# A change to a kernel

A Trainium2 kernel in raw Bass. Each change is traced through the code before it is run; then its result is given, and at the end why.

## The inputs

The reference program's inputs, by name, type and shape:

~~~text
x: float32 [1, 256, 256, 128]
L0_conv_mask: float32 [1, 256, 256]
L0_conv_ln_w: float32 [128]
L0_conv_ln_b: float32 [128]
L0_conv_w_tri: float32 [128, 4]
L0_conv_w_q: float32 [128, 128]
L0_conv_w_k: float32 [128, 128]
L0_conv_w_v: float32 [128, 128]
L0_conv_w_g: float32 [128, 128]
L0_conv_b_g: float32 [128]
L0_conv_w_o: float32 [128, 128]
L0_conv_b_o: float32 [128]
L1_conv_in_proj_w: float32 [512, 128]
L1_conv_conv_w: float32 [256, 1, 3, 3]
L1_conv_conv_b: float32 [256]
L1_conv_x_proj_w: float32 [4, 40, 256]
L1_conv_dt_projs_w: float32 [4, 256, 8]
L1_conv_dt_projs_b: float32 [4, 256]
L1_conv_A_logs: float32 [1024, 16]
L1_conv_Ds: float32 [1024]
L1_conv_ln_w: float32 [256]
L1_conv_ln_b: float32 [256]
L1_conv_out_proj_w: float32 [128, 256]
~~~

## The kernel

This version passes the check below. Parts that the changes do not touch are left out, as marked.

~~~python
import math
from contextlib import ExitStack
import concourse.bass as bass
from concourse import mybir
P = 128
ALU = mybir.AluOpType
ACT = mybir.ActivationFunctionType
F32 = mybir.dt.float32
BF16 = mybir.dt.bfloat16
def wait(eng, sem, value):
    if not (isinstance(value, int) and value <= 0):
        eng.wait_ge(sem, value)
def turns(n, h, more=0):
    return (n - h) * 8 + 16 * more
def layer0(nc, T, N):
    HD, NH = 32, 4
    NT = N // P
    x_rows = T["x"][0]
    xnT = nc.dram_tensor("l0_xnT", [N // 2, P, 2 * N], F32, kind="Internal").ap()
    trid = nc.dram_tensor("l0_tri", [NH, N, N], F32, kind="Internal").ap()
    maskd = nc.dram_tensor("l0_mask", [3, N, N], BF16, kind="Internal").ap()
    with ExitStack() as ctx:
        def sb(name, shape, dt=F32):
            return ctx.enter_context(nc.sbuf_tensor(name, shape, dt))
# ... lines 25 to 35 left out
        with ExitStack() as c:
            CH, TOK = 2 * N // P, P
            xin = c.enter_context(nc.sbuf_tensor("xin", [P, 2, TOK, P], F32))
            st = c.enter_context(nc.sbuf_tensor("gst", [P, 32, CH, 6], F32))
            mvg = c.enter_context(nc.sbuf_tensor("mvg", [P, 32, 2], F32))
            dev = c.enter_context(nc.sbuf_tensor("dev", [P, 32], F32))
            std = c.enter_context(nc.sbuf_tensor("std", [P, 32], F32))
            ps = c.enter_context(nc.psum_tensor("ps_stat", [P, 2, 512], F32))
            s_x = [c.enter_context(nc.semaphore(f"s_x0{h}")) for h in range(2)]
            s_w = c.enter_context(nc.semaphore("s_w0"))
            s_red = c.enter_context(nc.semaphore("s_red"))
            s_v = c.enter_context(nc.semaphore("s_v0"))
            s_p = c.enter_context(nc.semaphore("s_p0"))
            s_s = c.enter_context(nc.semaphore("s_s0"))
# ... lines 50 to 52 left out
                def _(sp):
                    for k in range(CH):
                        wait(sp, s_red, k - 1)
                        sp.dma_start(xin[:, k % 2].rearrange("p t c -> p (t c)"), xv[:, k]).then_inc(s_x[k % 2], 16)
                        if k == 0:
                            sp.dma_start(ident0[:], T["ident"]).then_inc(s_w, 16)
                            sp.dma_start(lw[:], T["l0_ln_w"].rearrange("(p o) -> p o", o=1)).then_inc(s_w, 16)
                            sp.dma_start(lb[:], T["l0_ln_b"].rearrange("(p o) -> p o", o=1)).then_inc(s_w, 16)
                    sp.wait_ge(s_w, 48)
# ... lines 62 to 87 left out
                def _(pe):
                    pe.wait_ge(s_v, 1)
                    pe.matmul(ps[:, 0, 0:32], mean_w[:], mvg[:, :, 0], start=True, stop=True).then_inc(s_p, 1)
                    pe.wait_ge(s_v, 4)
                    pe.matmul(ps[:, 1, 0:32], mean_w[:], dev[:], start=True, stop=True).then_inc(s_p, 1)
                @block.scalar
                def _(act):
                    act.wait_ge(s_p, 2)
                    nc.scalar.activation(std[:], ps[:, 1, 0:32], ACT.Sqrt, bias=eps0[:]).then_inc(s_s, 1)
        with ExitStack() as c:
            W2 = 2 * NT
            NP = N // 2
            BUFS = 4
            xt = c.enter_context(nc.sbuf_tensor("xt", [P, BUFS, W2, P], F32))
            xh = c.enter_context(nc.sbuf_tensor("xh", [P, BUFS, W2, P], F32))
            bs = c.enter_context(nc.sbuf_tensor("bs", [P, BUFS, W2, 6], F32))
            mv0 = c.enter_context(nc.sbuf_tensor("mv0", [P, BUFS, W2, 2], F32))
            sd = c.enter_context(nc.sbuf_tensor("sd", [P, BUFS, W2], F32))
            xo = c.enter_context(nc.sbuf_tensor("xo", [P, BUFS, W2 * P], F32))
            tr = c.enter_context(nc.sbuf_tensor("tr", [NH, BUFS, W2 * P], F32))
            wtri = c.enter_context(nc.sbuf_tensor("wtri", [P, NH], F32))
            mk = c.enter_context(nc.sbuf_tensor("mk", [P, NT, N], F32))
            mk1 = c.enter_context(nc.sbuf_tensor("mk1", [P, NT, N], F32))
            mb = c.enter_context(nc.sbuf_tensor("mb", [P, 3, NT, N], BF16))
            pt = c.enter_context(nc.psum_tensor("pt", [P, 2, 512], F32))
            pb = c.enter_context(nc.psum_tensor("pb", [NH, 2, 512], F32))
            s_w = c.enter_context(nc.semaphore("s_wB"))
            s_x = [c.enter_context(nc.semaphore(f"s_xB{h}")) for h in range(BUFS)]
            s_gn = c.enter_context(nc.semaphore("s_gn"))
            s_bn = c.enter_context(nc.semaphore("s_bn"))
            s_sd = c.enter_context(nc.semaphore("s_sd"))
            s_rc = c.enter_context(nc.semaphore("s_rc"))
            s_ln = c.enter_context(nc.semaphore("s_lnB"))
            s_t = c.enter_context(nc.semaphore("s_tB"))
            s_xo = c.enter_context(nc.semaphore("s_xo"))
            s_b = c.enter_context(nc.semaphore("s_bB"))
            s_tr = c.enter_context(nc.semaphore("s_tr"))
            s_so = [c.enter_context(nc.semaphore(f"s_so{h}")) for h in range(BUFS)]
            s_st = [c.enter_context(nc.semaphore(f"s_stB{h}")) for h in range(BUFS)]
            s_m = c.enter_context(nc.semaphore("s_mB"))
            s_mo = c.enter_context(nc.semaphore("s_moB"))
# ... lines 129 to 141 left out
            def dmas(n, h, more=0):
                return (n - h) * 16 // BUFS + 16 * more if isinstance(n, int) else (n - h) * (16 // BUFS) + 16 * more
# ... lines 144 to 148 left out
                    def load(n, h):
                        wait(sp, s_gn, n * 2 - 7)
                        src = x_rows[bass.ds(2 * n, 2)] if not isinstance(n, int) else x_rows[2 * n:2 * n + 2]
                        sp.dma_start(xt[:, h], src.rearrange("r (a p) c -> p (r a) c", p=P)).then_inc(s_x[h], 16)
                    def store_xn(n, h):
                        sp.wait_ge(s_xo, n + 1)
                        sp.dma_start(xnT[n] if isinstance(n, int) else xnT[bass.ds(n, 1)].rearrange("o p t -> (o p) t"), xo[:, h]).then_inc(s_so[h], 16)
                    def store_bias(n, h):
                        sp.wait_ge(s_tr, n + 1)
                        dst = trid[:, bass.ds(2 * n, 2), :] if not isinstance(n, int) else trid[:, 2 * n:2 * n + 2, :]
                        sp.dma_start(dst, tr[:, h].rearrange("h (r n) -> h r n", r=2)).then_inc(s_st[h], 16)
                    def turn(t, h, stages):
                        if not (isinstance(t, int) and t + 2 >= NP):
                            load(t + 2, (h + 2) % BUFS)
                        if "mid" in stages:
                            store_xn(t - 1, (h - 1) % BUFS)
                        if "end" in stages:
                            store_bias(t - 2, (h - 2) % BUFS)
# ... lines 167 to 177 left out
                def _(pool):
                    def turn(n, h, stages):
                        if "new" not in stages:
                            return
                        pool.wait_ge(s_x[h], dmas(n, h, 1))
                        wait(pool, s_t, n - 3)
                        nc.gpsimd.tensor_tensor(xh[:, h], xt[:, h], gmx[:].unsqueeze(1).to_broadcast([P, W2, P]), ALU.subtract).then_inc(s_gn, 1)
                        pool.wait_ge(s_gn, n * 2 + 1)
                        nc.gpsimd.tensor_tensor(xh[:, h], xh[:, h], grx[:].unsqueeze(1).to_broadcast([P, W2, P]), ALU.mult).then_inc(s_gn, 1)
                    pairs(pool, turn)
# ... lines 188 to 257 left out
        with ExitStack() as c:
            def sc(name, shape, dt=F32):
                return c.enter_context(nc.sbuf_tensor(name, shape, dt))
            def sem(name):
                return c.enter_context(nc.semaphore(name))
# ... lines 263 to 288 left out
            banks = c.enter_context(nc.psum_tensor("banks", [P, 8, 512], F32))
# ... lines 290 to 311 left out
            def all_rows(eng, turn):
                turn(0, 0, ("new",))
                turn(1, 1, ("new", "mid"))
                for r in (2, 3, 4):
                    turn(r, r % 2, ("new", "mid", "end"))
                with eng.Fori(2, N // 2 - 1) as i:
                    turn(2 * i + 1, 1, ("new", "mid", "end"))
                    turn(2 * i + 2, 0, ("new", "mid", "end"))
                turn(N - 1, 1, ("new", "mid", "end"))
                turn(N, 0, ("mid", "end"))
                turn(N + 1, 1, ("end",))
# ... lines 323 to 335 left out
                    def load_row(r, h):
                        sp.dma_start(xn[:, h], xnT[bass.ds((r - h) // 2, 1), :, h * N:h * N + N].rearrange("o p t -> (o p) t")).then_inc(s_xn[h], 16)
                        for d in range(NH):
                            sp.dma_start(mrow[HD * d:HD * d + 3, h], maskd[:, bass.ds(r, 1), :].rearrange("q o n -> q (o n)")).then_inc(s_mk[h], 16)
# ... lines 340 to 368 left out
                    def turned(r, h):
                        for d in range(NH):
                            pe.wait_ge(s_ex, r * NH + (d + 1))
                            for k in range(NT):
                                for a in range(NT):
                                    mm = pe.transpose(banks[:, 2 + d, (k * NT + a) * P:(k * NT + a + 1) * P],
                                                      ss[:, h, d, a, k * P:(k + 1) * P], ident0[:])
                            mm.then_inc(s_tf, 1)
                    def sums(r, h, d):
                        if d == 0:
                            wait(pe, s_gs, r)
                            pe.wait_ge(s_ve, r * 2 + 1)
                        pe.wait_ge(s_ta if d % 2 else s_tv, r * 2 + (d // 2 + 1))
                        for k in range(NT):
                            mm = pe.matmul(ps_o[HD * d:HD * d + HD, 0:N], vv[:, h, k, HD * d:HD * d + HD], pT[:, d, k],
                                           start=(k == 0), stop=(k == NT - 1))
                        if d == NH - 1:
                            mm.then_inc(s_o, 1)
# ... lines 387 to 397 left out
                    def turn_factors(r):
                        pe.wait_ge(s_dn, r * 2 + 2)
                        wait(pe, s_xe, r - 1)
                        for a in range(NT):
                            mm = pe.transpose(ps_x[:, a * P:(a + 1) * P], den[:, a].rearrange("p h d -> p (h d)"), ident0[:])
                        mm.then_inc(s_gt, 1)
                    def output(r, h):
                        pe.wait_ge(s_gs, r + 1)
                        pe.wait_ge(s_xr[h], turns(r, h, 1))
                        pe.wait_ge(s_fc, min(r + 2, N) if isinstance(r, int) else r + 2)
                        wait(pe, s_xe, r)
                        for a in range(NT):
                            dst = ps_x[:, N + a * P:N + (a + 1) * P]
                            pe.matmul(dst, wo0[:], goT[:, h, a * P:(a + 1) * P], start=True, stop=False)
                            mm = pe.matmul(dst, xr[:, h, a], ident0[:], start=False, stop=True)
                        mm.then_inc(s_xf, 1)
# ... lines 414 to 471 left out
                    def factors(r, h):
                        dve.wait_ge(s_ex, r * NH + NH)
                        dve.wait_ge(s_ge, r + 1)
                        wait(dve, s_gt, r)
                        nc.vector.scalar_tensor_tensor(out=den[:].rearrange("p a h d -> p (a h) d"),
                                                       in0=ge[:, h].rearrange("p a (h d) -> p (a h) d", h=NH), scalar=1.0,
                                                       in1=se[:, h].rearrange("p a h -> p (a h)").unsqueeze(2).to_broadcast([P, NT * NH, HD]),
                                                       op0=ALU.add, op1=ALU.mult).then_inc(s_dn, 1)
                        dve.wait_ge(s_dn, r * 2 + 1)
                        nc.vector.reciprocal(den[:], den[:]).then_inc(s_dn, 1)
                    def gated(r, h):
                        dve.wait_ge(s_o, r + 1)
                        dve.wait_ge(s_fc, r + 1)
                        wait(dve, s_xf, r - 1)
                        nc.vector.tensor_tensor(goT[:, h], ps_o[:, 0:N], fT[:], ALU.mult).then_inc(s_gs, 1)
# ... lines 487 to 516 left out
                    def minus(r, h, d):
                        dve.wait_ge(s_sm, r * NH + (d + 1))
                        nc.vector.tensor_scalar(nmx[:, h, d], mx[:, h, d], -1.0, None, ALU.mult).then_inc(s_nm, 1)
# ... lines 520 to 533 left out
        with ExitStack() as c:
            RN = 8
            NC = N // RN
            xa = c.enter_context(nc.sbuf_tensor("xa", [P, 2, RN, N], F32))
            xb = c.enter_context(nc.sbuf_tensor("xb", [P, 2, RN, N + 2], F32))
            z = c.enter_context(nc.sbuf_tensor("z", [P, N + 2], F32))
            s_i = c.enter_context(nc.semaphore("s_iN"))
            s_x = [c.enter_context(nc.semaphore(f"s_xN{h}")) for h in range(2)]
            s_n = c.enter_context(nc.semaphore("s_nN"))
            s_o = [c.enter_context(nc.semaphore(f"s_oN{h}")) for h in range(2)]
            s_z = c.enter_context(nc.semaphore("s_zN"))
            def chunks(eng, step):
                step(0, 0)
                step(1, 1)
                with eng.Fori(1, NC // 2) as i:
                    step(2 * i, 0)
                    step(2 * i + 1, 1)
            with nc.Block() as block:
                @block.sync
                def _(sp):
                    sp.wait_ge(s_i, 1)
                    for edge in (0, N + 1):
                        sp.dma_start(T["xgp"][:, edge], z[:]).then_inc(s_z, 16)
                    def step(k, h):
                        wait(sp, s_n, k - 1)
                        sp.dma_start(xa[:, h], T["x1T"][:, bass.ds(RN * k, RN), :]).then_inc(s_x[h], 16)
                    chunks(sp, step)
                    sp.wait_ge(s_z, 32)
                @block.scalar
                def _(act):
                    def step(k, h):
                        act.wait_ge(s_n, k + 1)
                        act.dma_start(T["xgp"][:, bass.ds(RN * k + 1, RN), :], xb[:, h]).then_inc(s_o[h], 16)
                    chunks(act, step)
                    for h in range(2):
                        act.wait_ge(s_o[h], 8 * NC)
                @block.vector
                def _(dve):
                    nc.vector.memset(z[:], 0.0)
                    nc.vector.memset(xb[:], 0.0).then_inc(s_i, 1)
                    dve.wait_ge(s_i, 1)
                    def step(k, h):
                        dve.wait_ge(s_x[h], turns(k, h, 1))
                        wait(dve, s_o[h], turns(k, h))
                        nc.vector.tensor_scalar(xb[:, h, :, 1:N + 1], xa[:, h], gm[:], gs[:], ALU.subtract, ALU.mult).then_inc(s_n, 1)
                    chunks(dve, step)
def layer1(nc, T, H, W):
    NB_ROW = W // 32
    NB = (H // 16) * NB_ROW
    KS = (0, 2, 1, 3)
    TABLES = "natural_log_exp_and_others"
    NST = 16
    UN = 4 * NST
    HB = 4
    PLAIN_ODD = (5, 13)
    C_EVEN = ()
    def turned(v):
        return v % 2 == 1 and v % NST not in PLAIN_ODD
    def c_pool(v):
        return v % 2 == 1 or v % NST in C_EVEN
    def turned_of(v):
        return sum(turned(w) for w in range(v))
    def plain_of(v):
        return v - turned_of(v)
    def c_pool_of(v):
        return sum(c_pool(w) for w in range(v))
    def c_dve_of(v):
        return v - c_pool_of(v)
    def before(of, v, b):
        return (b * 4 + v // NST) * of(NST) + of(v % NST)
    NT, NP, NCP, NCD = turned_of(UN), plain_of(UN), c_pool_of(UN), c_dve_of(UN)
    with ExitStack() as ctx:
        def sb(name, shape, dt=F32):
            return ctx.enter_context(nc.sbuf_tensor(name, shape, dt))
        def sem(name):
            return ctx.enter_context(nc.semaphore(name))
        dA = ctx.enter_context(nc.psum_tensor("dA", [P, 2, 512], F32))
        dbx = ctx.enter_context(nc.psum_tensor("dbx", [P, 2, 512], F32))
        yps = ctx.enter_context(nc.psum_tensor("yps", [P, 4, 256], F32))
        cps = ctx.enter_context(nc.psum_tensor("cps", [P, 512], F32))
        misc = ctx.enter_context(nc.psum_tensor("misc", [P, 512], F32))
# ... lines 615 to 667 left out
        bscr = nc.dram_tensor("l1_bscr", [2, 2 * NST, 512], F32, kind="Internal").ap()
        with ExitStack() as c2:
            def sb2(name, shape, dt=F32):
                return c2.enter_context(nc.sbuf_tensor(name, shape, dt))
# ... lines 672 to 681 left out
            s_ld = c2.enter_context(nc.semaphore("s_ld1"))
            s_ld2 = c2.enter_context(nc.semaphore("s_ld2"))
            s_zero = c2.enter_context(nc.semaphore("s_zero1"))
            s_v = c2.enter_context(nc.semaphore("s_v1"))
            s_scaled = c2.enter_context(nc.semaphore("s_scaled"))
            s_tp = c2.enter_context(nc.semaphore("s_tp1"))
            s_cp = c2.enter_context(nc.semaphore("s_cp1"))
            s_a = c2.enter_context(nc.semaphore("s_a1"))
# ... lines 690 to 702 left out
                        (opw, T["out_proj_w"]),
                        (ident[:], T["ident"]),
                        (pfwd[:], T["pfwd"]),
                        (pbwd[:], T["pbwd"].rearrange("o l q -> l o q")),
                        (selF, T["selc"]),
                    ]
                    for dst, src in loads:
                        sp.dma_start(dst, src, allow_slow_non_contiguous=True).then_inc(s_ld, 16)
                    sp.wait_ge(s_zero, 1)
                    for k in range(4):
                        for f in range(2):
                            sp.dma_start(dpw[:, k, f, 96:104], T["dt_projs_w"][k, f * P:(f + 1) * P, :]).then_inc(s_ld2, 16)
                    sp.wait_ge(s_ld, 16 * 14)
                    sp.wait_ge(s_ld2, 16 * 8)
                @block.vector
                def _(dve):
                    nc.vector.memset(dpw, 0.0).then_inc(s_zero, 1)
                    nc.vector.memset(wx[:], 0.0).then_inc(s_v, 1)
                    nc.vector.memset(zeros[:], 0.0)
                    nc.vector.memset(xdbl[:], 0.0)
                    nc.vector.memset(dA[:], 0.0)
                    nc.vector.memset(dAs[:], 0.0)
                    nc.vector.memset(epsc[:], 1e-5)
                    dve.wait_ge(s_ld, 16 * 14)
                    dve.wait_ge(s_v, 1)
                    for f in range(2):
                        for t in range(9):
                            last = nc.vector.tensor_scalar(tmpw[:, f * 9 + t], win[:, f], cw[:, f, t:t + 1], None, ALU.mult)
                    last.then_inc(s_scaled, 1)
                    nc.vector.tensor_copy(selc[:], selF)
                    nc.vector.tensor_scalar(dtc[:], dtb[:], -1.0, 20.0, ALU.mult, ALU.add)
                    nc.vector.tensor_tensor(dsum[:], dsr[:, 0], dsr[:, 1], ALU.add).then_inc(s_v, 1)
                    dve.wait_ge(s_v, 2)
                    nc.vector.tensor_tensor(dsum[:], dsum[:], dsr[:, 2], ALU.add).then_inc(s_v, 1)
                    dve.wait_ge(s_v, 3)
                    nc.vector.tensor_tensor(dsum[:], dsum[:], dsr[:, 3], ALU.add).then_inc(s_v, 1)
                    nc.vector.tensor_scalar(nident[:], ident[0:96, 0:96], -1.0, None, ALU.mult)
                    dve.wait_ge(s_v, 4)
                    for f in range(2):
                        nc.vector.tensor_scalar(dsd[:, f], ident[:], dsum[:, f:f + 1], None, ALU.mult)
                    dve.wait_ge(s_a, 1)
                    nc.vector.tensor_scalar(aneg[:], a4[:], -1.0, None, ALU.mult)
                    wcf = wconv.rearrange("p f t c -> p (f t) c")
                    for n in range(18):
                        dve.wait_ge(s_tp, n + 1)
                        nc.vector.tensor_copy(wcf[:, n], misc[:, 0:P]).then_inc(s_cp, 1)
                    n = 18
                    for f in range(2):
                        dve.wait_ge(s_tp, n + 1)
                        nc.vector.tensor_copy(wz[:, f], misc[:, 0:P]).then_inc(s_cp, 1)
                        n += 1
                    for k in range(4):
                        for f in range(2):
                            dve.wait_ge(s_tp, n + 1)
                            for r in (0, 32, 64):
                                nc.vector.tensor_copy(wx[:, k, f, r:r + NST], misc[:, 8 + NST:8 + 2 * NST])
                            nc.vector.tensor_copy(wx[:, k, f, 16:32], misc[:, 8:8 + NST])
                            nc.vector.tensor_copy(wx[:, k, f, 96:104], misc[:, 0:8]).then_inc(s_cp, 1)
                            n += 1
                    for k in range(4):
                        for f in range(2):
                            dve.wait_ge(s_tp, n + 1)
                            nc.vector.tensor_copy(wdt[:, k, f], misc[0:104, 0:P]).then_inc(s_cp, 1)
                            n += 1
                    for f in range(2):
                        dve.wait_ge(s_tp, n + 1)
                        nc.vector.tensor_copy(wo[:, f], misc[:, 0:P]).then_inc(s_cp, 1)
                        n += 1
                @block.scalar
                def _(act):
                    act.wait_ge(s_ld, 16 * 14)
                    nc.scalar.activation(a4[:], a4[:], ACT.Exp).then_inc(s_a, 1)
                @block.tensor
                def _(pe):
                    pe.wait_ge(s_ld, 16 * 14)
                    pe.wait_ge(s_ld2, 16 * 8)
                    pe.wait_ge(s_scaled, 1)
                    n = 0
                    srcs = [tmpw[:, t] for t in range(18)] + [win[:, 2], win[:, 3]]
                    srcs += [xpw[:, k, f * P:(f + 1) * P] for k in range(4) for f in range(2)]
                    srcs += [dpw[:, k, f] for k in range(4) for f in range(2)]
                    srcs += [opw[:, f * P:(f + 1) * P] for f in range(2)]
                    for src in srcs:
                        if n:
                            pe.wait_ge(s_cp, n)
                        rows, cols = src.shape[0], src.shape[1]
                        pe.transpose(misc[0:cols, 0:rows], src, ident[0:rows, 0:rows]).then_inc(s_tp, 1)
                        n += 1
        s_dec = sem("s_dec")
        s_inp = sem("s_inp")
        s_scan = sem("s_scan")
        s_hc = sem("s_hc")
        s_hcp = sem("s_hcp")
        s_cld = [sem(f"s_cld{q}") for q in range(2)]
        s_xld = sem("s_xld")
        s_fill = sem("s_fill")
        s_dba = sem("s_dba")
        s_cf = sem("s_cf")
        s_ce = sem("s_ce")
        s_cb = sem("s_cb")
        s_y = sem("s_y")
        s_yout = sem("s_yout")
        s_bst = sem("s_bst")
        s_bld = [sem(f"s_bld{q}") for q in range(2)]
        s_soft = sem("s_soft")
        s_dtu = sem("s_dtu")
        s_mf = sem("s_mf")
        s_me = sem("s_me")
        s_xg = sem("s_xg")
        s_x1 = sem("s_x1")
        s_x1w = sem("s_x1w")
        s_silu = sem("s_silu")
        s_stat = sem("s_stat")
        s_rs = sem("s_rs")
        s_nm = sem("s_nm")
        s_ln = sem("s_ln")
        s_g = sem("s_g")
        s_ot = sem("s_ot")
        XPROJ, DT0, DT1 = (0, 16, 32, 49), (4, 20, 36, 52), (6, 22, 38, 54)
        OUT_AT = 41
        DTU_AT = (9, 25, 41, 57)
        JOBS = {}
        for q in range(4):
            kind = "pre" if q == 3 else "own"
            JOBS[XPROJ[q]] = (kind, "xproj", (q + 1) % 4)
            JOBS[XPROJ[q] + 1] = (kind, "split", (q + 1) % 4, 1)
            JOBS[XPROJ[q] + 2] = (kind, "split", (q + 1) % 4, 2)
            JOBS[DT0[q]] = (kind, "dt", (q + 1) % 4, 0)
            JOBS[DT1[q]] = (kind, "dt", (q + 1) % 4, 1)
        for q, u in enumerate((3, 10)):
            JOBS[u] = ("post", "unpermute", q)
        for q, u in enumerate((19, 35)):
            JOBS[u] = ("post", "turn_back", q)
        JOBS[OUT_AT] = ("post", "out", 0)
        for f, u in enumerate((8, 9)):
            JOBS[u] = ("own", "gate", f)
        TAPS = ((0, 2, 4, 6, 8, 9), (0, 2, 3, 4, 5, 6, 7, 8, 9))
        for f, u in enumerate((11, 24)):
            for t in range(len(TAPS[f]) - 1):
                JOBS[u + t] = ("pre", "conv", f, t)
        for q, u in enumerate((43, 44)):
            JOBS[u] = ("pre", "to_pixels", q)
        for p, u in enumerate((45, 46, 47, 48)):
            JOBS[u] = ("pre", "permute", p)
        SIDE = {}
        for q in range(4):
            kind = "pre" if q == 3 else "own"
            for k, at in enumerate((4, 10, 12)):
                SIDE[16 * q + at] = (kind, (q + 1) % 4, k)
        DS_AT, LN_AT, GATED_AT, SILU_AT = (7, 8, 9, 10), 12, 39, 40
        def fills(job):
            return not (job[1] == "conv" and job[3] < len(TAPS[job[2]]) - 2)
        def order(kinds):
            return [JOBS[u] for u in sorted(JOBS) if JOBS[u][0] in kinds and fills(JOBS[u])]
        PRE = order(("pre",))
        FIRST, FULL = order(("pre", "own")), order(("pre", "own", "post"))
        LAST = order(("own", "post"))
        POST = order(("post",))
        class Phase:
            def __init__(self, kinds, jobs, b, before):
                self.kinds, self.jobs, self.b, self.before = kinds, jobs, b, before
            def misc(self, job):
                return self.before + self.jobs.index(job) + 1
            def has(self, job):
                return job is not None and job[0] in self.kinds
        def phases(eng, emit):
            n = len(PRE)
            emit(Phase(("pre", "own"), FIRST, 0, n))
            n += len(FIRST)
            if NB > 2:
                with eng.Fori(1, NB - 1) as b:
                    emit(Phase(("pre", "own", "post"), FULL, b, (b - 1) * len(FULL) + n))
            n += (NB - 2) * len(FULL)
            emit(Phase(("own", "post"), LAST, NB - 1, n))
            return n + len(LAST)
        PRO = Phase(("pre",), PRE, -1, 0)
        pre_slots = [u for u in sorted(JOBS) if JOBS[u][0] == "pre"]
        post_slots = [u for u in sorted(JOBS) if JOBS[u][0] == "post"]
        xgp = T["xgp"]
        x1d = T["x1T"]
        outd = T["out"]
        def row0(b):
            return b // NB_ROW * 8 if not isinstance(b, int) else (b // NB_ROW) * 8
        def col0(b):
            return b % NB_ROW * 32
        with nc.Block() as block:
            @block.sync
            def _(sp):
                def load_xg(b):
                    for s in range(2):
                        for q in range(2):
                            sp.dma_start(xg[:, s, 5 * q:5 * q + 5, :],
                                         xgp[:, bass.ds(row0(b) + (s * (H // 2) + 5 * q), 5), bass.ds(col0(b), 34)]).then_inc(s_xg, 16)
                def load_x1(b):
                    for s in range(2):
                        sp.dma_start(x1[:, s], x1d[:, bass.ds(row0(b) + s * (H // 2), 8), bass.ds(col0(b), 32)]).then_inc(s_x1, 16)
                def write_b(ph, step, b):
                    n = b * 4 + step
                    sp.wait_ge(s_me, ph.misc(("own" if step else "pre", "xproj", step)))
                    sp.dma_start(bscr[step % 2], xdbl[0:32, step % 2, :]).then_inc(s_bst, 16)
                    sp.wait_ge(s_bst, n * 16 + 16)
                def load_b(q, b):
                    step = q // 2
                    if not (isinstance(b, int) and 8 * b + q < 2):
                        sp.wait_ge(s_inp, before(plain_of, 8 * q - 9, b))
                    sp.dma_start(bb[:, q % 2], bscr[step % 2, NST + 8 * (q % 2):NST + 8 * (q % 2) + 8:2].partition_broadcast(P)).then_inc(s_bld[q % 2], 16)
                def load_c(q, b):
                    step = q // 2
                    if not (isinstance(b, int) and 8 * b + q < 2):
                        sp.wait_ge(s_hcp, before(c_pool_of, 8 * q - 8, b))
                    sp.dma_start(cc[:, q % 2], bscr[step % 2, 8 * (q % 2) + 1:8 * (q % 2) + 8:2].partition_broadcast(P)).then_inc(s_cld[q % 2], 16)
                def load_x(step, b):
                    n = b * 4 + step
                    if not (isinstance(n, int) and n < 1):
                        last = max(PLAIN_ODD + C_EVEN)
                        sp.wait_ge(s_hcp, before(c_pool_of, 16 * step - 16 + last + 1 + last % 2, b))
                    rows = [NST + st for st in PLAIN_ODD] + list(C_EVEN)
                    for k, row in enumerate(rows):
                        sp.dma_start(bx[:, k], bscr[step % 2, row].partition_broadcast(P)).then_inc(s_xld, 16)
                def store(b):
                    for s in range(2):
                        for w in range(4):
                            dst = outd[0, bass.ds(row0(b) + s * (H // 2), 8), bass.ds(col0(b) + 8 * w, 8), :]
                            sp.dma_start(dst, outt[64 * s:64 * s + 64, w, :]).then_inc(s_ot, 16)
                sp.sem_inc(s_ot, 16)
                load_xg(0)
                write_b(PRO, 0, 0)
                load_x(0, 0)
                for q in range(2):
                    load_b(q, 0)
                    load_c(q, 0)
                def body(ph):
                    b = ph.b
                    if "post" in ph.kinds:
                        load_x1(b - 1)
                    write_b(ph, 1, b)
                    load_b(2, b)
                    load_c(2, b)
                    if "pre" in ph.kinds:
                        sp.wait_ge(s_mf, ph.misc(("own", "gate", 1)))
                        load_xg(b + 1)
                    load_b(3, b)
                    load_x(1, b)
                    load_c(3, b)
                    write_b(ph, 2, b)
                    load_b(4, b)
                    load_c(4, b)
                    load_b(5, b)
                    load_x(2, b)
                    load_c(5, b)
                    write_b(ph, 3, b)
                    load_b(6, b)
                    load_c(6, b)
                    if "post" in ph.kinds:
                        sp.wait_ge(s_me, ph.misc(("post", "out", 0)))
                        store(b - 1)
                    load_b(7, b)
                    load_x(3, b)
                    load_c(7, b)
                    if "pre" in ph.kinds:
                        write_b(ph, 0, b + 1)
                        load_b(0, b + 1)
                        load_c(0, b + 1)
                        load_b(1, b + 1)
                        load_x(0, b + 1)
                        load_c(1, b + 1)
                phases(sp, body)
                load_x1(NB - 1)
                sp.wait_ge(s_me, len(PRE) + len(FIRST) + (NB - 2) * len(FULL) + len(LAST) + len(POST))
                store(NB - 1)
                sp.wait_ge(s_ot, 16 * 8 * NB + 16)
            @block.tensor
            def _(pe):
                def job(ph, j, b):
                    kind, what = j[0], j[1]
                    if what == "conv" and j[3] > 0:
                        pass
                    else:
                        n = ph.misc(j if fills(j) else ("pre", "conv", j[2], len(TAPS[j[2]]) - 2)) - 1
                        if not (isinstance(n, int) and n == 0):
                            pe.wait_ge(s_me, n)
                    if what == "conv":
                        f, slot = j[2], j[3]
                        if f == 0 and slot == 0:
                            pe.wait_ge(s_xg, b * 64 + 64)
                        for t in range(TAPS[f][slot], TAPS[f][slot + 1]):
                            dy, dx = t // 3, t % 3
                            mm = pe.matmul(misc[:, :], wconv[:, f, t], xg[:, :, dy:dy + 8, dx:dx + 32],
                                           start=(t == 0), stop=(t == 8))
                        if t == 8:
                            mm.then_inc(s_mf, 1)
                    elif what == "to_pixels":
                        q = j[2]
                        pe.wait_ge(s_silu, b + 1)
                        for p in range(2):
                            for f in range(2):
                                mm = pe.transpose(misc[:, (2 * p + f) * P:(2 * p + f + 1) * P], xc[:, f, 2 * q + p], ident[:])
                        mm.then_inc(s_mf, 1)
                    elif what == "permute":
                        p = j[2]
                        for f in range(2):
                            mm = pe.matmul(misc[:, f * 256:f * 256 + 256], xcT[:, p, f * P:(f + 1) * P], pfwd[:], start=True, stop=True)
                        mm.then_inc(s_mf, 1)
                    elif what == "xproj":
                        step = j[2]
                        for f in range(2):
                            mm = pe.matmul(misc[0:104, :], wx[:, KS[step], f], xs[:, KS[step] % 2, f],
                                           start=(f == 0), stop=(f == 1))
                        mm.then_inc(s_mf, 1)
                    elif what == "dt":
                        step, f = j[2], j[3]
                        pe.matmul(misc[:, :], wdt[:, KS[step], f], xdbl[0:104, step % 2], start=True, stop=True).then_inc(s_mf, 1)
                    elif what == "gate":
                        pe.matmul(misc[:, :], wz[:, j[2]], xg[:, :, 1:9, 1:33], start=True, stop=True).then_inc(s_mf, 1)
                    elif what == "split":
                        pe.matmul(misc[0:96, :], nident[:], part[:, j[2] % 2], start=False, stop=True,
                                  skip_group_check=True).then_inc(s_mf, 1)
                    elif what == "unpermute":
                        q = j[2]
                        pe.wait_ge(s_yout, b * 4 + 4)
                        for p in range(2):
                            for o in range(2):
                                mm = pe.matmul(misc[:, p * 256:p * 256 + 256], pbwd[:, o], yT[:, 2 * q + p, o * 256:o * 256 + 256],
                                               start=(o == 0), stop=(o == 1))
                        mm.then_inc(s_mf, 1)
                    elif what == "turn_back":
                        q = j[2]
                        if q == 0:
                            pe.wait_ge(s_ln, b + 1)
                        for f in range(2):
                            for p in range(2):
                                mm = pe.transpose(misc[:, (2 * f + p) * P:(2 * f + p + 1) * P], yp[:, 2 * q + p, f * P:(f + 1) * P], ident[:])
                        mm.then_inc(s_mf, 1)
                    elif what == "out":
                        pe.wait_ge(s_g, b + 1)
                        pe.wait_ge(s_x1w, b + 1)
                        for p in range(4):
                            dst = misc[:, p * P:(p + 1) * P]
                            for f in range(2):
                                pe.matmul(dst, g[:, f, p * P:(p + 1) * P], wo[:, f], start=(f == 0), stop=False)
                            mm = pe.matmul(dst, x1w[:, p * P:(p + 1) * P], ident[:], start=False, stop=True)
                        mm.then_inc(s_mf, 1)
                def spread_c(ph, u):
                    step = u // NST
                    if u % NST == 0:
                        pe.wait_ge(s_me, ph.misc(("own" if step else "pre", "split", step, 2)))
                    pe.matmul(cps[:, :], selc[:, u % NST], part[:, u // NST % 2], start=True, stop=True).then_inc(s_cb, 1)
                def side(step, k, b):
                    n = b * 4 + step
                    if k == 0:
                        for p in range(4):
                            mm = pe.transpose(cps[:, p * P:(p + 1) * P], xdbl[:, step % 2, p * P:(p + 1) * P], ident[:])
                    else:
                        if k == 1:
                            pe.wait_ge(s_dtu, n + 1)
                        for p in range(2):
                            for f in range(2):
                                at = (2 * (k - 1) + p) * P
                                mm = pe.transpose(cps[:, (2 * p + f) * P:(2 * p + f + 1) * P], dtu[:, step % 2, f, at:at + P], ident[:])
                    mm.then_inc(s_cf, 1)
                def fill(v, b):
                    pe.wait_ge(s_dba, b * NT + (turned_of(v) + 1))
                    wait(pe, s_scan, b * UN + (v - 1))
                    for p in range(4):
                        for f in range(2):
                            mm = pe.transpose(dbx[:, f, p * P:(p + 1) * P], dbT[:, turned_of(v) % 2, p, f * P:(f + 1) * P], ident[:])
                    mm.then_inc(s_fill, 1)
                def total(u, b):
                    if c_pool(u):
                        pe.wait_ge(s_hcp, b * NCP + (c_pool_of(u) + 1))
                    else:
                        pe.wait_ge(s_hc, b * NCD + (c_dve_of(u) + 1))
                    first = u % 32 == 0
                    for p in range(4):
                        if first and p % 2 == 0 and (u or not (isinstance(b, int) and b == 0)):
                            pe.wait_ge(s_yout, b * 4 + (2 if u else 0) - 1 + p // 2)
                        for f in range(2):
                            mm = pe.matmul(yps[:, p, f * P:(f + 1) * P], hc[:, u % HB, f * 512 + p * P:f * 512 + (p + 1) * P],
                                           ident[:], is_transpose=True, start=first and p % 2 == 0 and f == 0,
                                           stop=(u % 32 == 31), skip_group_check=True)
                    mm.then_inc(s_y, 1)
                    if u in DS_AT:
                        p = DS_AT.index(u)
                        for f in range(2):
                            pe.matmul(yps[:, p, f * P:(f + 1) * P], xs[:, 0, f, p * P:(p + 1) * P], dsd[:, f],
                                      start=False, stop=False, skip_group_check=True)
                def at(ph, kind):
                    return {"pre": ph.b + 1, "own": ph.b, "post": ph.b - 1}[kind]
                def job_of(ph, u):
                    j = JOBS.get(u)
                    if ph.has(j):
                        job(ph, j, at(ph, j[0]))
                for u in pre_slots:
                    job(PRO, JOBS[u], 0)
                for k in range(3):
                    if k:
                        pe.wait_ge(s_ce, k)
                    side(0, k, 0)
                pe.wait_ge(s_ce, 3)
                spread_c(PRO, 0)
                fill(1, 0)
                def body(ph):
                    b = ph.b
                    last = "pre" not in ph.kinds
                    for u in range(0, UN, 2):
                        if turned(u + 3) and u + 3 < UN:
                            fill(u + 3, b)
                        elif u + 3 > UN and not last:
                            fill(u + 3 - UN, b + 1)
                        if u:
                            total(u - 1, b)
                        elif not (isinstance(b, int) and b == 0):
                            total(UN - 1, b - 1)
                        if not c_pool(u):
                            pe.wait_ge(s_hc, b * NCD + (c_dve_of(u) + 1))
                        c = SIDE.get(u)
                        if ph.has(c):
                            side(c[1], c[2], at(ph, c[0]))
                        job_of(ph, u)
                        total(u, b)
                        if ph.has(c):
                            pe.wait_ge(s_ce, (at(ph, c[0]) * 4 + c[1]) * 3 + (c[2] + 1))
                        if u + 2 < UN and not c_pool(u + 2):
                            spread_c(ph, u + 2)
                        elif u + 2 == UN and not last:
                            spread_c(ph, 0)
                        job_of(ph, u + 1)
                n = phases(pe, body)
                total(UN - 1, NB - 1)
                for u in post_slots:
                    job(Phase(("post",), POST, NB, n), JOBS[u], NB - 1)
            @block.scalar
            def _(act):
                def take(ph, j, b):
# ... lines 1137 to 1157 left out
                    elif what == "xproj":
                        n = b * 4 + j[2]
                        wait(act, s_bst, n * 16 - 16)
                        nc.scalar.copy(xdbl[0:104, j[2] % 2], misc[0:104, :])
                        wait(act, s_cb, n * (NCD // 4) - NCD // 4)
# ... lines 1163 to 1182 left out
                def silus(ph, conv, gate, b):
                    nc.scalar.preload_act_table(ACT.Silu)
                    act.wait_ge(s_me, ph.misc(("pre", "conv", 1, len(TAPS[1]) - 2) if conv else ("own", "gate", 1)))
                    if gate:
                        wait(act, s_g, b)
                        last = nc.scalar.activation(sz[:], zraw[:], ACT.Silu)
                    if conv:
                        last = nc.scalar.activation(xc[:], xc[:], ACT.Silu)
                    last.then_inc(s_silu, 1)
                    nc.scalar.preload_act_table_set(TABLES)
                def rstd_of(b):
                    act.wait_ge(s_stat, b * 2 + 2)
                    nc.scalar.activation(rstd[:], mv[:, :, 1], ACT.Ln, bias=epsc[:]).then_inc(s_rs, 1)
                    act.wait_ge(s_rs, b * 2 + 1)
                    nc.scalar.activation(rstd[:], rstd[:], ACT.Exp, scale=-0.5).then_inc(s_rs, 1)
                def ln_apply(b):
                    act.wait_ge(s_nm, b * 2 + 2)
                    for p in range(4):
                        last = nc.scalar.activation(yp[:, p], yp[:, p], ACT.Identity, bias=nmr[:, p:p + 1], scale=rstd[:, p:p + 1])
                    last.then_inc(s_ln, 1)
# ... lines 1203 to 1221 left out
                def side(step, k, b):
                    n = b * 4 + step
                    act.wait_ge(s_cf, n * 3 + (k + 1))
                    if k == 0:
                        nc.scalar.copy(bT[:, step % 2], cps[:].rearrange("p (w n) -> p w n", w=4)[:, :, NST:2 * NST]).then_inc(s_ce, 1)
                    else:
                        nc.scalar.copy(dtuT[:, step % 2, 2 * k - 2:2 * k], cps[:].rearrange("p (w c) -> p w c", w=2)).then_inc(s_ce, 1)
                def scale(v, b, blocks):
                    step, st = v // NST, v % NST
                    if st == 1:
                        act.wait_ge(s_ce, (b * 4 + step) * 3 + (2 + blocks[-1] // 2))
                    if blocks[0] == 0:
                        wait(act, s_fill, b * NT + (turned_of(v) - 1))
                    for p in blocks:
                        last = nc.scalar.mul(dbT[:, turned_of(v) % 2, p], dtuT[:, step % 2, p], bT[:, step % 2, p, st:st + 1])
                    if blocks[-1] == 3:
                        last.then_inc(s_dba, 1)
                def residual(b):
                    act.wait_ge(s_x1, b * 32 + 32)
                    nc.scalar.copy(x1w.rearrange("p (w r x) -> p r w x", w=4, x=8),
                                   x1[:].rearrange("p s y (w x) -> p (s y) w x", x=8)).then_inc(s_x1w, 1)
                def order_out(o, b):
                    act.wait_ge(s_y, b * UN + 32 * (o + 1))
                    for h in range(2):
                        nc.scalar.copy(yT[:, 2 * h:2 * h + 2, 256 * o:256 * o + 256],
                                       yps[:, 2 * h:2 * h + 2]).then_inc(s_yout, 1)
# ... lines 1248 to 1258 left out
                def take_of(ph, u):
                    j = JOBS.get(u)
                    if ph.has(j):
                        take(ph, j, {"pre": ph.b + 1, "own": ph.b, "post": ph.b - 1}[j[0]])
                def body(ph):
                    b = ph.b
                    last = "pre" not in ph.kinds
                    for u in range(0, UN, 2):
                        if u + 2 < UN:
                            decay(ph, u + 2, b)
                        elif not last:
                            decay(ph, 0, b + 1)
                        take_of(ph, u - 1)
                        if u + 3 < UN:
                            decay(ph, u + 3, b)
                        elif not last:
                            decay(ph, 1, b + 1)
                        if u == SILU_AT:
                            silus(ph, not last, True, b)
                        c = SIDE.get(u)
                        v, at = (u + 5, b) if u + 5 < UN else (u + 5 - UN, b + 1)
                        scaled = turned(v) and (u + 5 < UN or not last)
                        if scaled:
                            scale(v, at, (0, 1))
                            if not (ph.has(c) and c[2] == 2):
                                scale(v, at, (2, 3))
                        if ph.has(c):
                            side(c[1], c[2], b + 1 if c[0] == "pre" else b)
                            if scaled and c[2] == 2:
                                scale(v, at, (2, 3))
                        if u == 0 and "post" in ph.kinds:
                            order_out(1, b - 1)
                        if u == 32:
                            order_out(0, b)
                        take_of(ph, u)
                        if "post" in ph.kinds:
                            if u == LN_AT + 2:
                                rstd_of(b - 1)
                            if u == LN_AT + 4:
                                ln_apply(b - 1)
                            if u == LN_AT + 16:
                                residual(b - 1)
# ... lines 1301 to 1311 left out
                def softplus(step, f, b):
                    n = b * 4 + step
                    dve.wait_ge(s_soft, n * 6 + (3 * f + 3))
                    if f == 0:
                        wait(dve, s_dtu, n - 1)
                    nc.vector.scalar_tensor_tensor(out=dtv[:, step % 2, f], in0=misc[:], scalar=dtb[:, KS[step], f:f + 1], in1=vab[:, f],
                                                   op0=ALU.add, op1=ALU.max).then_inc(s_me, 1)
# ... lines 1319 to 1335 left out
                def times_c(v, b):
                    dve.wait_ge(s_scan, b * UN + (v + 1))
                    dve.wait_ge(s_cb, b * NCD + (c_dve_of(v) + 1))
                    wait(dve, s_y, b * UN + (v + 1 - HB))
                    nc.vector.tensor_tensor(hc[:, v % HB].rearrange("p (f c) -> p f c", f=2),
                                            hst[:, v % 4].rearrange("p (f c) -> p f c", f=2),
                                            cps[:].unsqueeze(1).to_broadcast([P, 2, 512]), ALU.mult).then_inc(s_hc, 1)
                def ln_stats(ph, b):
                    dve.wait_ge(s_me, ph.misc(("post", "unpermute", 1)))
                    for p in range(4):
                        last = nc.vector.bn_stats(bst[:, p], yp[:, p])
                    last.then_inc(s_stat, 1)
                    dve.wait_ge(s_stat, b * 2 + 1)
                    nc.vector.memset(held[:], 0.0)
                    for p in range(4):
                        last = nc.vector.bn_aggr(mv[:, p], bst[:, p])
                    last.then_inc(s_stat, 1)
# ... lines 1353 to 1355 left out
                def body(ph):
                    b = ph.b
                    last = "pre" not in ph.kinds
                    for u in range(UN):
                        if u + 1 < UN:
                            scan(u + 1, b)
                        elif not last:
                            scan(0, b + 1)
                        if not c_pool(u):
                            times_c(u, b)
                        j = JOBS.get(u - 2)
                        if ph.has(j) and j[1] == "dt":
                            softplus(j[2], j[3], b + 1 if j[0] == "pre" else b)
                        if "post" in ph.kinds and u == LN_AT:
                            ln_stats(ph, b - 1)
# ... lines 1371 to 1402 left out
                def ln_shift(b):
                    pool.wait_ge(s_rs, b * 2 + 2)
                    nc.gpsimd.tensor_tensor(nmr[:], mv[:, :, 0], rstd[:], ALU.mult).then_inc(s_nm, 1)
                    pool.wait_ge(s_nm, b * 2 + 1)
                    nc.gpsimd.tensor_tensor(nmr[:], zeros[:, 0:4], nmr[:], ALU.subtract).then_inc(s_nm, 1)
                def dtu_of(ph, step, b):
                    pool.wait_ge(s_me, ph.misc(("own" if step else "pre", "dt", step, 1)))
                    nc.gpsimd.tensor_tensor(dtu[:, step % 2], dtv[:, step % 2], xs[:, KS[step] % 2], ALU.mult).then_inc(s_dtu, 1)
                def gated(ph, b):
                    pool.wait_ge(s_me, ph.misc(("post", "turn_back", 1)))
                    nc.gpsimd.tensor_tensor(g[:], g[:], sz[:].rearrange("p f w c -> p f (w c)"), ALU.mult).then_inc(s_g, 1)
# ... lines 1414 to 1416 left out
                def body(ph):
                    b = ph.b
                    last = "pre" not in ph.kinds
                    for u in range(0, UN, 2):
                        if c_pool(u):
                            times_c(u, b)
                            times_c(u + 1, b)
                        for v in (u + 4, u + 5):
                            if v % 2 == 0 or v % NST in PLAIN_ODD:
                                if v < UN:
                                    inputs(v, b)
                                elif not last:
                                    inputs(v - UN, b + 1)
                        if not c_pool(u):
                            times_c(u + 1, b)
                        for q in range(4):
                            if u + 1 == DTU_AT[q] and not (q == 3 and last):
                                dtu_of(ph, (q + 1) % 4, b + 1 if q == 3 else b)
                        if "post" in ph.kinds:
                            if u + 1 == LN_AT + 3:
                                ln_shift(b - 1)
                            if u + 1 == GATED_AT:
                                gated(ph, b - 1)
# ... lines 1440 to 1444 left out
    def hilbert(n, x, y):
        d, s = 0, n // 2
        while s > 0:
            rx = 1 if x & s > 0 else 0
            ry = 1 if y & s > 0 else 0
            d += s * s * (3 * rx ^ ry)
            if ry == 0:
                if rx == 1:
                    x, y = s - 1 - x, s - 1 - y
                x, y = y, x
            s //= 2
        return d
    order = np.argsort(np.array([hilbert(8, x, y) for y in range(8) for x in range(8)]))
# ... lines 1458 to 1470 left out
def build(nc, given, out, N):
    x1T = nc.dram_tensor("x1T", [P, N, N], F32, kind="Internal").ap()
    xgp = nc.dram_tensor("xgp", [P, N + 2, N + 2], F32, kind="Internal").ap()
    first = {name[len("L0_conv_"):]: ap for name, ap in given.items() if name.startswith("L0_conv_")}
    second = {name[len("L1_conv_"):]: ap for name, ap in given.items() if name.startswith("L1_conv_")}
    consts = {name: given[name] for name in ("ident", "group", "pfwd", "pbwd", "selc")}
    layer0(nc, {**first, **consts, "l0_ln_w": first["ln_w"], "l0_ln_b": first["ln_b"], "x": given["x"], "x1T": x1T, "xgp": xgp}, N)
    layer1(nc, {**second, **consts, "x1T": x1T, "xgp": xgp, "out": out}, N, N)
def kernel(**inputs):
# ... lines 1480 to 1485 left out
    for name, a in list(inputs.items()) + list(shape_constants().items()):
        a = _np.ascontiguousarray(a)
        arrays[f"in_{name}_dram"] = a
        given[name] = nc.dram_tensor(f"in_{name}_dram", a.shape, _mybir.dt.from_np(a.dtype), kind="ExternalInput").ap()
    N = inputs["x"].shape[1]
    build(nc, given, nc.dram_tensor("out_0_dram", (1, N, N, P), _mybir.dt.float32, kind="ExternalOutput").ap(), N)
# ... lines 1492 to 1494 left out
~~~

## The check

Each version is built for the chip and then run in the instruction-level simulator with its race detector on. The run must end, and the outputs must be finite and agree with the reference within bounds. A version can fail by a data race, a semaphore race, a deadlock, NaN or inf, wrong values, a read of memory that it has not written, or a refusal by the build. The simulator fills memory that was never written with NaN and refuses most reads of bytes that still belong to an earlier tile.

## Change 1, to the kernel above

~~~diff
--- before.py
+++ after.py
@@ -900,11 +900,12 @@
                     n = b * 4 + step
                     sp.wait_ge(s_me, ph.misc(("own" if step else "pre", "xproj", step)))
                     sp.dma_start(bscr[step % 2], xdbl[0:32, step % 2, :]).then_inc(s_bst, 16)
-                    sp.wait_ge(s_bst, n * 16 + 16)
                 def load_b(q, b):
                     step = q // 2
                     if not (isinstance(b, int) and 8 * b + q < 2):
                         sp.wait_ge(s_inp, before(plain_of, 8 * q - 9, b))
+                    if q % 2 == 0:
+                        sp.wait_ge(s_bst, (b * 4 + step) * 16 + 16)
                     sp.dma_start(bb[:, q % 2], bscr[step % 2, NST + 8 * (q % 2):NST + 8 * (q % 2) + 8:2].partition_broadcast(P)).then_inc(s_bld[q % 2], 16)
                 def load_c(q, b):
                     step = q // 2
~~~

### Trace

1. The diff has two hunks, both on the sync queue.
 - Hunk 1 removes `sp.wait_ge(s_bst, n * 16 + 16)` from the end of `write_b`. It touches semaphore `s_bst` and the DRAM scratch `bscr` [2, 32, 512].
 - Hunk 2 adds, in `load_b` for even q, `sp.wait_ge(s_bst, (b * 4 + step) * 16 + 16)` before the load into `bb[:, q % 2]`. No buffer, shape or index changes.

2. Values of the moved wait. For q = 2·step, `step = q // 2`, so (b*4+step)*16+16 equals the old n*16+16.
 - b=0, q=0: 16. b=0, q=2: 32. q=4: 48. q=6: 64.
 - Middle trip b=1: q=0 (called as `load_b(0, b + 1)` from the b=0 body) gives 80; q=2 gives 96.
 - Last trip b=NB-1, q=6: 64·NB, and exactly 4·NB writes occur (one in the prologue, three per body, one more per body that has "pre").
 The thresholds are all reachable, and `b` in the Fori is used in the same kind of expression as before.

3. Can two `s_bst` increments now be in flight together, so that a wait is met by the wrong one? The order in `body` is `write_b(ph, 1, b)`, `load_b(2, b)`, ..., `write_b(ph, 2, b)`, `load_b(4, b)`, ..., `write_b(ph, 3, b)`, `load_b(6, b)`, ..., `write_b(ph, 0, b + 1)`, `load_b(0, b + 1)`. Each write is followed by its even `load_b` before the next write, and in the prologue `load_b(0, 0)` comes before the body's first write. So at most one write is outstanding, and the count is unambiguous. This closes.

4. Can the new place deadlock? The wait now stands after `sp.wait_ge(s_inp, before(plain_of, 8 * q - 9, b))`. `s_bst` is raised by the write DMA itself, already issued by then, and nothing waits on the sync engine having passed that wait. ACT's `wait(act, s_bst, n * 16 - 16)` before refilling `xdbl` depends on DMA completion only, and keeps its value. Parts of `inputs` are left out, but the `s_inp` threshold and its place before the load are the same. No new cycle appears in the printed lines.

5. Which reads of `bscr` relied on the removed wait? There are three readers: `load_b`, `load_c` and `load_x`. All are issued by sync.
 - Step 1 in the body: `write_b(1)`, `load_b(2)` waits, then `load_c(2)`, `load_b(3)`, `load_x(1)`, `load_c(3)`. All come after the wait.
 - Step 2: `load_b(4)` waits, then `load_c(4)`, `load_b(5)`, `load_x(2)`, `load_c(5)`. Covered.
 - Step 3: `load_b(6)` waits; `load_c(6)`, `load_b(7)`, `load_x(3)`, `load_c(7)` follow. Covered.
 - Step 0 of the next block: `load_b(0, b + 1)` waits, then `load_c(0)`, `load_b(1)`, `load_x(0, b + 1)`, `load_c(1)`. Covered.

6. The prologue has another order:
 `write_b(PRO, 0, 0)`
 `load_x(0, 0)`
 `for q in range(2): load_b(q, 0); load_c(q, 0)`
 Is `load_x(0, 0)` ordered after the write? In it, n = 0 is an int below 1, so the `s_hcp` wait is skipped. Its rows are `NST + st` for st in (5, 13), that is 21 and 29, with `C_EVEN` empty. It issues at once two DMAs reading `bscr[0, 21]` and `bscr[0, 29]`. The write just issued is `bscr[0] <- xdbl[0:32, 0, :]`, which covers rows 0 to 31. So both rows overlap, and no wait stands between; the first `s_bst` wait, 16, is in `load_b(0, 0)`, issued after both reads.

7. Does the shared issuing engine order them? The Trainium skill's DMA page states that two DMAs through the same engine are not ordered: a later one can read stale bytes that an earlier one writes, and only a wait on the first one's completion semaphore before issue orders them. So the prologue read of `bscr[0]` races with its write on every schedule. The consumer's `s_xld` wait comes only after the load has read, so it does not order that read behind the write.

8. What would the bytes be? `bscr` is an Internal DRAM tensor with no earlier writer in the printed lines, so a read that overtakes would meet the NaN fill in place of the rows meant for `bx`, used by plain odd states 5 and 13. That is a consequence depending on timing; the missing order itself is certain.

9. Write-after-read on `bscr[step % 2]` by the write two steps later: `write_b` keeps its `s_me` wait, and its issue is still preceded by the `s_inp`/`s_hcp` waits of the loads in between. The removed wait concerned only the write's own end, so nothing is lost there.

10. Weighing: semaphore counts and progress hold, and all body readers are covered by the even `load_b`. The one fault is `load_x(0, 0)` reading `bscr[0]` rows 21 and 29 with the write unfinished. The forecast is that the race detector reports an unordered DRAM write and read; a NaN or unwritten-read report is the less likely first sign.

Verdict before the run: it fails with a data race (chance of passing: 4 in 100).

### Result

The version failed with a data race.

~~~text
RaceCondition: Single-core race (core 0)
READ(l1_bscr) without proper synchronization with prior op WRITE(l1_bscr) that updates s_bst to 16, but this READ only waited on s_bst >= 0. Both are SDMA packets (numbered per (queue, engine) ring, over the whole run, in the order their producers registered them): prior is packets on HWDGE queue of SP (qSPDynamicHW) engines 0,1,2,3,4,5,6,7,8,9,10,11,12,13,14,15 (#2258 on engine 0); current is packets on HWDGE queue of SP (qSPDynamicHW) engines 0,1,2,3,4,5,6,7,8,9,10,11,12,13,14,15 (#2259 on engine 0): the two DMAs spray these bytes over their engines differently (or the simulator does not kno [cut]
Prior Instruction I-3259 :  SP DMACopy wait:S[s_me]>=9 out=[dt.float32@l1_bscr_set:[[512, 32], [1, 512]]] in=[dt.float32@xdbl_set:[[1024, 32], [1, 512]]] queue=qSPDynamicHW mode=Copy oob_is_err=True cce_op=AluOpType.bypass single_packet=False ant_dge_precooked=True  update:S[s_bst]+=16
Current Instruction I-3260 :  SP DMACopy out=[dt.float32@bx_set:[[1024, 128], [1, 512]]] in=[dt.float32@l1_bscr_set+10752:[[0, 128], [1, 512]]] queue=qSPDynamicHW mode=Copy oob_is_err=True cce_op=AluOpType.bypass single_packet=False ant_dge_precooked=True  update:S[s_xld]+=16
~~~

## Trying a fix

Step 6 found it: I-3259 is `write_b(PRO, 0, 0)`, I-3260 the `load_x(0, 0)` read of row 21 (offset 10752), before any `s_bst` wait; the message's engine text is cut. Placing `load_x(0, 0)` after `load_b(0, 0)` supplies 16 for both rows and keeps the moved wait.

~~~diff
--- before.py
+++ after.py
@@ -929,8 +929,8 @@
                 load_xg(0)
                 write_b(PRO, 0, 0)
-                load_x(0, 0)
                 for q in range(2):
                     load_b(q, 0)
                     load_c(q, 0)
+                load_x(0, 0)
                 def body(ph):
                     b = ph.b
~~~

`load_b(0, 0)` now waits for `s_bst` at 16 before all five other prologue loads, rows 21 and 29 included. None of the prologue loads waits on a compute engine, so the later `load_x(0, 0)` brings no deadlock, and every semaphore count stays. The body already has an even `load_b` between each write and its readers. The remaining risk is an order in left-out lines; a pass is expected. Chance of passing: 95 in 100.

The patched version passed the check.

The run confirms that with `load_x(0, 0)` behind the loop the check reports no race and no deadlock; the patched version was not run on a chip. The patch cures the fault and keeps the moved wait in even `load_b`. It gives up issuing the two `bx` reads ahead of the prologue's `bb` and `cc` loads. Directly after `load_b(0, 0)` would serve as well. "All five other prologue loads" counts only the DMAs that read `bscr`; `load_xg(0)` is issued before the wait.

## Why change 1 failed

The deciding rule is on the Trainium skill's DMA page: one queue or engine does not order a read behind an earlier DMA's write; only a wait for the full completion count does. Before the change, `sp.wait_ge(s_bst, n * 16 + 16)` at the end of `write_b` gave every later reader of `bscr` that order, the prologue's `load_x(0, 0)` included. A chip could without it load stale bytes into `bx` (not run).

The trace in hindsight. The forecast was right. Step 6 decided it by running the prologue separately from the body, and step 7 supplied the ordering rule.

Step 1 counts two hunks, but the diff prints one hunk with two changed places. Step 4's clause that nothing waits on the sync engine having passed that wait is false as written: `load_xg(b + 1)` is issued after `load_b(2, b)`, and PE waits for it on `s_xg`. Its conclusion needs only that the awaited write is already issued and ends by itself. The thresholds and the write count of step 2 hold on a recount: 1 + 3·NB + (NB − 1) = 4·NB.

Step 9 rests partly on left-out lines: that the `s_inp` and `s_hcp` waits imply finished reads depends on what `inputs` and the Pool `times_c` wait for. Step 4 also leaves `inputs` unseen. The patched version's pass supports both in the simulator only. Step 8's NaN outcome was not shown by these runs.

To carry over. When a completion wait moves from a DMA write into one of its readers, list every reader in issue order, the prologue separately from the loop body, and check that each one is either issued after the reader that now holds the wait, on the same engine, or has an order of its own behind the write's completion.
